# Residual pre-accumulation re-split between the Pool and Vector engines, with the last group's tail steps reordered on the Pool, Vector and Tensor queues

A Trainium2 kernel in raw Bass, reviewed for correctness before it was run.

## The reference

~~~python
import numpy as np
import jax
import jax.numpy as jnp
def _softmax(x, axis=-1):
    return jax.nn.softmax(x, axis=axis)
def _gelu(x):
    return jax.nn.gelu(x, approximate=True)
def _silu(x):
    return jax.nn.silu(x)
def _sigmoid(x):
    return jax.nn.sigmoid(x)
def _layernorm(x, axis=-1, eps=1e-05):
    m = jnp.mean(x, axis=axis, keepdims=True)
    v = jnp.var(x, axis=axis, keepdims=True)
    return (x - m) / jnp.sqrt(v + eps)
def _scatter_add(tgt, idx, src, axis=0):
    return tgt.at[idx].add(src)
def _segment_sum(src, seg, n):
    return jax.ops.segment_sum(src, seg, n)
kernel_name = 'mk_adaln_d1_jaxref_r8_b87bcb'
def setup_inputs(seed: int=0):
    np.random.seed(seed)
    _w = jnp.asarray
    def _L0_attn_setup():
        import jax, jax.numpy as jnp
        import numpy as np
        NHEAD = 8
        ATTN_EPS = 1e-06
        LN_EPS = 1e-05
        def _layernorm(y, g, b):
            mu = jnp.mean(y, axis=-1, keepdims=True)
            var = jnp.var(y, axis=-1, keepdims=True)
            return (y - mu) * jax.lax.rsqrt(var + LN_EPS) * g + b
        key = jax.random.key(seed)
        ks = jax.random.split(key, 6)
        B, L, D = (2, 1024, 128)
        s = 1.0 / np.sqrt(D)
        return {'x': jax.random.normal(ks[0], (B, L, D), jnp.float32), 'Wq': jax.random.normal(ks[1], (D, D), jnp.float32) * s, 'Wm': jax.random.normal(ks[2], (D, D), jnp.float32) * s, 'W1': jax.random.normal(ks[3], (D, 2 * D), jnp.float32) * s, 'W2': jax.random.normal(ks[4], (2 * D, D), jnp.float32) * (1.0 / np.sqrt(2 * D)), 'g1': jnp.ones((D,), jnp.float32), 'b1': jnp.zeros((D,), jnp.float32), 'g2': jnp.ones((D,), jnp.float32), 'b2': jnp.zeros((D,), jnp.float32)}
    _L0_attn_in = _L0_attn_setup()
    def _L0_ffn_setup():
        import jax, jax.numpy as jnp
        import numpy as np
        key = jax.random.key(seed)
        k0, k1, k2, k3 = jax.random.split(key, 4)
        B, S, D, F, E = (8, 256, 128, 256, 8)
        x = jax.random.normal(k0, (B, S, D), dtype=jnp.float32)
        Wg = jax.random.normal(k1, (D, E), dtype=jnp.float32) * 0.02
        W1 = jax.random.normal(k2, (E, D, F), dtype=jnp.float32) * 0.02
        W2 = jax.random.normal(k3, (E, F, D), dtype=jnp.float32) * 0.02
        return {'x': x, 'Wg': Wg, 'W1': W1, 'W2': W2}
    _L0_ffn_in = _L0_ffn_setup()
    _L0_c = _w((lambda *s: np.random.randn(*s).astype(np.float32) * 0.05)(2, 128))
    _L0_wmod = _w((lambda *s: np.random.randn(*s).astype(np.float32) * 0.05)(128, 6 * 128) * 128 ** (-0.5))
    _d = {'L0_attn_x': _L0_attn_in['x'], 'L0_attn_Wq': _L0_attn_in['Wq'], 'L0_attn_Wm': _L0_attn_in['Wm'], 'L0_attn_W1': _L0_attn_in['W1'], 'L0_attn_W2': _L0_attn_in['W2'], 'L0_attn_g1': _L0_attn_in['g1'], 'L0_attn_b1': _L0_attn_in['b1'], 'L0_attn_g2': _L0_attn_in['g2'], 'L0_attn_b2': _L0_attn_in['b2'], 'L0_ffn_Wg': _L0_ffn_in['Wg'], 'L0_ffn_W1': _L0_ffn_in['W1'], 'L0_ffn_W2': _L0_ffn_in['W2'], 'L0_c': _L0_c, 'L0_wmod': _L0_wmod}
    _x0 = _d['L0_attn_x']
    _d['L0_attn_x'] = jax.random.normal(jax.random.fold_in(jax.random.key(seed), 1), (2, 2048, 128), dtype=_x0.dtype)
    del _x0
    return _d
def reference(L0_attn_x, L0_attn_Wq, L0_attn_Wm, L0_attn_W1, L0_attn_W2, L0_attn_g1, L0_attn_b1, L0_attn_g2, L0_attn_b2, L0_ffn_Wg, L0_ffn_W1, L0_ffn_W2, L0_c, L0_wmod):
    def _L0_attn_ref(x, Wq, Wm, W1, W2, g1, b1, g2, b2):
        import jax, jax.numpy as jnp
        import numpy as np
        NHEAD = 8
        ATTN_EPS = 1e-06
        LN_EPS = 1e-05
        def _layernorm(y, g, b):
            mu = jnp.mean(y, axis=-1, keepdims=True)
            var = jnp.var(y, axis=-1, keepdims=True)
            return (y - mu) * jax.lax.rsqrt(var + LN_EPS) * g + b
        B, L, D = x.shape
        H = NHEAD
        d = D // H
        q = (x @ Wq).reshape(B, L, H, d)
        feat = jax.nn.elu(q) + 1.0
        Q = feat
        K = feat
        V = q / L
        KV = jnp.einsum('nshd,nshv->nhdv', K, V)
        Ksum = K.sum(axis=1)
        Z = 1.0 / (jnp.einsum('nlhd,nhd->nlh', Q, Ksum) + ATTN_EPS)
        msg = jnp.einsum('nlhd,nhdv,nlh->nlhv', Q, KV, Z) * L
        msg = msg.reshape(B, L, D) @ Wm
        x = x + _layernorm(msg, g1, b1)
        mlp = jax.nn.relu(msg @ W1) @ W2
        x = x + _layernorm(mlp, g2, b2)
        return x
    def _L0_ffn_ref(x, Wg, W1, W2):
        import jax, jax.numpy as jnp
        import numpy as np
        B, S, D = x.shape
        E = Wg.shape[1]
        T = B * S
        cap = max(1, T // E)
        xt = x.reshape(T, D)
        logits = xt @ Wg
        probs = jax.nn.softmax(logits, axis=-1)
        pT = probs.T
        _, top_idx = jax.lax.top_k(pT, cap)
        sel = jnp.zeros((E, T), dtype=bool).at[jnp.arange(E)[:, None], top_idx].set(True)
        masked = jnp.where(sel, pT, -jnp.inf)
        assigned = sel.any(axis=0)
        tok2exp = jnp.where(assigned, jnp.argmax(masked, axis=0), jnp.argmax(pT, axis=0))
        weights = jnp.take_along_axis(probs, tok2exp[:, None], axis=1)[:, 0]
        out = jnp.zeros_like(xt)
        for e in range(E):
            gate = jnp.where(tok2exp == e, weights, 0.0)
            h = jax.nn.gelu(xt @ W1[e], approximate=False) @ W2[e]
            out = out + gate[:, None] * h
        return out.reshape(B, S, D)
    x = L0_attn_x
    mod = (_silu(L0_c) @ L0_wmod).reshape(L0_c.shape[0], 6, 1, -1)
    sa, ca, ga, sb, cb, gb = (mod[:, 0], mod[:, 1], mod[:, 2], mod[:, 3], mod[:, 4], mod[:, 5])
    ga = (2 * (ga >= 0) - 1) * jnp.maximum(jnp.abs(ga), 0.25)
    gb = (2 * (gb >= 0) - 1) * jnp.maximum(jnp.abs(gb), 0.25)
    h = _layernorm(x, axis=-1) * (1 + ca) + sa
    x = x + ga * _L0_attn_ref(h, L0_attn_Wq, L0_attn_Wm, L0_attn_W1, L0_attn_W2, L0_attn_g1, L0_attn_b1, L0_attn_g2, L0_attn_b2)
    h = _layernorm(x, axis=-1) * (1 + cb) + sb
    x = x + gb * _L0_ffn_ref(h, L0_ffn_Wg, L0_ffn_W1, L0_ffn_W2)
    return x
_drawn_inputs = setup_inputs
def setup_inputs(seed=0):
    import zlib
    import numpy as np
    out = dict(_drawn_inputs(seed))
    spreads = {'L0_attn_g1': (1.0, 0.2),
     'L0_attn_b1': (0.0, 0.334),
     'L0_attn_g2': (1.0, 0.2),
     'L0_attn_b2': (0.0, 0.332)}
    factors = {'L0_ffn_Wg': 8.0, 'L0_ffn_W1': 8.0, 'L0_ffn_W2': 8.0}
    for name, (base, spread) in spreads.items():
        noise = np.random.default_rng([zlib.crc32(name.encode()), seed]).standard_normal(out[name].shape)
        drawn = base * np.exp(spread * noise) if base else spread * noise
        out[name] = jnp.asarray(drawn.astype(out[name].dtype))
    for name, factor in factors.items():
        out[name] = (out[name] * factor).astype(out[name].dtype)
    return out
~~~

## The kernel before

This version passed the check below.

Parts that the change does not touch are left out, as marked.

~~~python
from contextlib import ExitStack
import concourse.bass as bass
from concourse import mybir
F32 = mybir.dt.float32
BF16 = mybir.dt.bfloat16
I32 = mybir.dt.int32
ALU = mybir.AluOpType
ACT = mybir.ActivationFunctionType
AX = mybir.AxisListType
P = 128
B, L, D = 2, 2048, 128
H, HD = 8, 16
E, F = 8, 256
CAP = B * L // E
TB = L // P
NT = B * TB
GT = 4
G = NT // GT
GB = G // B
W = GT * P
LN_EPS = 1e-5
ATTN_EPS = 1e-6
BITS = 3
HALF = 15
ROUNDS = HALF // BITS
NC = 2 ** BITS
DV = 5
POOLACC = 5
NI = NT + E - 1
R = 16
RO = 12
RW = 4
LAG = E - 1
NB = NT // 2
QUARTERS = 4
LOW = 1 << HALF
BIG = 8193
TINY = 2.0 ** -120
def build(nc, x, Wq, Wm, W1, W2, g1, b1, g2, b2, Wg, EW1, EW2, c, wmod, table, out):
    with ExitStack() as ctx:
        ctx.enter_context(nc.allow_low_precision(reason="sums kept in bf16 are whole numbers up to 256, which it holds exactly"))
        def sb(name, shape, dt=F32):
            return ctx.enter_context(nc.sbuf_tensor(name, shape, dt))
        def psum(name):
            return ctx.enter_context(nc.psum_tensor(name, [P, 512], F32))
        def sem(name):
            return ctx.enter_context(nc.semaphore(name))
        x_sb = sb("x_sb", [P, NT, D])
        featT = sb("featT", [P, NT * P])
        feat = sb("feat", [P, NT, D])
        h2 = sb("h2", [P, NT, D])
        ew = sb("ew", [P, E, F])
        wq = sb("wq", [P, D]); wm = sb("wm", [P, D]); w1 = sb("w1", [P, F]); w2 = sb("w2", [P, 2, D])
        wg = sb("wg", [P, E]); wmod_sb = sb("wmod_sb", [P, 6 * D]); cT = sb("cT", [P, B])
        rows = sb("rows", [P, 4, D])
        wmT = sb("wmT", [P, D])
        wmx = sb("wmx", [P, D + F])
        wqm = sb("wqm", [P, B, D])
        qbias = sb("qbias", [P, B, D])
        ident = sb("ident", [P, P]); ones = sb("ones", [P, P]); same16 = sb("same16", [P, P])
        before = sb("before", [P, P], BF16); bmo = sb("bmo", [P, P], BF16); onesb = sb("onesb", [P, P], BF16)
        neghalf = sb("neghalf", [P, 8]); srow = sb("srow", [P, 2, ROUNDS, NC]); jst = sb("jst", [P, 2, ROUNDS, NC])
        jc = sb("jc", [P, NC])
        same16b = sb("same16b", [P, P], BF16); fill = sb("fill", [P, NC - 1], BF16); shift = sb("shift", [P, 2, B * E], BF16)
# ... lines 65 to 70 left out
        gaR = sb("gaR", [P, B, D]); gbR = sb("gbR", [P, B, D]); sgn = sb("sgn", [P, B, D]); modr = sb("modr", [P, B, 5 * D])
        rA = sb("rA", [P, B, D]); rB = sb("rB", [P, B, D]); rC = sb("rC", [P, B, D]); rD = sb("rD", [P, B, D])
        cbR = sb("cbR", [P, B, D]); dgb = sb("dgb", [P, D])
        bsum = sb("bsum", [P, D]); rowm = sb("rowm", [P, 4])
        bn = sb("bn", [P, G, GT, 6]); mv = sb("mv", [P, G, GT, 2]); ve = sb("ve", [P, G, GT]); rs = sb("rs", [P, G, GT])
        xn = sb("xn", [P, G, GT, D]); h2T = sb("h2T", [P, 2, W]); hT = sb("hT", [P, 2, W]); ex = sb("ex", [P, 2, W])
        ksp = sb("ksp", [P, G]); ksum = sb("ksum", [P, B]); ksel = sb("ksel", [P, B, H]); kdiag = sb("kdiag", [P, B, P])
        gts = sb("gts", [P, B, P]); kvt = sb("kvt", [P, B, P]); mall = sb("mall", [P, B, D + F])
        z = sb("z", [P, 2, GT * H]); qp = sb("qp", [P, 2, W]); qT = sb("qT", [P, 2, W])
        hid = sb("hid", [P, 2, 2, W]); ssq = sb("ssq", [P, 2, 2 * GT]); yv = sb("yv", [P, 2, 2 * GT]); yr = sb("yr", [P, 2, 2 * GT])
        u1 = sb("u1", [P, 3, GT, D]); u2 = sb("u2", [P, 2, GT, D]); t2 = sb("t2", [P, GT, D]); t1 = sb("t1", [P, GT, D])
        sqj = sb("sqj", [P, 2, 2 * GT, D], BF16)
        mx = sb("mx", [P, B, TB]); pr = sb("pr", [P, B, E, TB]); pe_ = sb("pe_", [P, B, E, TB]); sm = sb("sm", [P, B, TB])
# ... lines 84 to 103 left out
        spaces = {"featT": featT[:, :], "feat": feat[:, :, :].rearrange("p t d -> p (t d)"),
                  "xn": xn[:, :, :, :].rearrange("p g t d -> p (g t d)")}
        used = dict.fromkeys(spaces, 0)
        def take(name, width):
# ... lines 108 to 123 left out
        ecmp = take("feat", NI * E).rearrange("p (j e) -> p j e", e=E)
        row = take("xn", R * 2 * D).rearrange("p (k c) -> p k c", c=2 * D)
        xt, yacc = x_sb, h2
        o_sb = u1[:, :, :, :].rearrange("p a t d -> p (a t) d")
        junk = hT[:, :, :].rearrange("p a c -> p (a c)").bitcast(BF16).rearrange("p (n c) -> p n c", c=B * P)
# ... lines 129 to 133 left out
        names = """ld_c ld_mod ld_wq ld_attn ld_moe consts
            silu_exp silu_done mod_cols cols_ready mod_rows rows_read sums_ready wmT_ready wmT_done wmw1_ready wmx_done qb_ready prep_done rows_done
            stats1 rs1 xn1 tx hT_done q_ready neg_done exp_done feat_done tf ft_done gt_done acc_done acc_late
            ks_done gts_done kv_ready kvt_done mall_ready mall_done
            den_ready z_done qp_done tq qT_done y1_ready m1_ready relu0 relu1 y2_ready sq1 sq2 u1_done u2_done yr_done x1_done
# ... lines 139 to 143 left out
        S = {n: sem(n) for n in names}
# ... lines 145 to 151 left out
        def mall_bank(b):
            return (pH1[:, 0:D + F], pL[:, P:P + D + F])[b]
        def bgroup(t, g):
            return t[:, g * GT:(g + 1) * GT, :]
        def row4(r):
            return r.unsqueeze(1).to_broadcast([P, GT, D])
        @block.sync
        def _(sp):
            xv = x.rearrange("b (p t) d -> b p t d", p=P)
            tv = table.rearrange("(b p t) c -> b p t c", b=B, p=P)
            sp.dma_start(bgroup(x_sb, 0), xv[0, :, 0:GT, :]).then_inc(ld_x[0], 16)
            sp.dma_start(wmod_sb[:, :], wmod).then_inc(S["ld_mod"], 16)
            sp.dma_start(wq[:, :], Wq).then_inc(S["ld_wq"], 16)
            weights = [(wm[:, :], Wm), (w1[:, :], W1), (w2[:, :, :], W2.rearrange("(k p) d -> p k d", p=P))]
            for g in range(1, G):
                t0 = g % GB * GT
                if g > 1 and weights:
                    dst, src = weights.pop(0)
                    sp.dma_start(dst, src).then_inc(S["ld_attn"], 16)
                sp.dma_start(bgroup(x_sb, g), xv[g // GB, :, t0:t0 + GT, :]).then_inc(ld_x[g], 16)
            for k in range(2):
                sp.dma_start(ew[:, :, k * D:(k + 1) * D], EW2.rearrange("e (k p) d -> k p e d", p=P)[k]).then_inc(S["ld_moe"], 16)
            for g in range(G):
                t0 = g % GB * GT
                sp.wait_ge(S["x1_done"], g + 1)
                sp.dma_start(tv[g // GB, :, t0:t0 + GT, D:2 * D], bgroup(x_sb, g)).then_inc(S["tab_done"], 16)
                sp.wait_ge(S["h2t_done"], g + 1)
                sp.dma_start(tv[g // GB, :, t0:t0 + GT, 0:D], bgroup(h2, g)).then_inc(S["tab_done"], 16)
            sp.wait_ge(S["items_done"], 1)
            for i in range(NI):
                e = sp.value_load(eid[0:1, i:i + 1], min_val=0, max_val=E - 1)
                if i >= RW:
                    sp.wait_ge(S["up_ready"], i - RW + 1)
                sp.dma_start(wcur[:, i % RW:i % RW + 1, :], EW1[bass.ds(e, 1), :, :].rearrange("e d f -> d e f"))\
                  .then_inc(w_loaded[i % RW], 16)
            for k in range(RO):
                sp.wait_ge(scattered[k], 16 * ((NT - 1 - k) // RO + 1))
        @block.gpsimd
        def _(gp):
            n = 0
            def link(ins):
                nonlocal n
                n += 1
                ins.then_inc(S["pool"], 1)
                gp.wait_ge(S["pool"], n)
            gp.memset(ident[:, :], 0.0)
            gp.memset(ones[:, :], 1.0)
            link(gp.memset(neghalf[:, :], -0.5))
            gp.affine_select(out=ident[:, :], in_=ident[:, :], compare_op=ALU.not_equal, fill=1.0, base=0,
                             pattern=[[-1, P]], channel_multiplier=1).then_inc(S["consts"], 1)
            def rsqrt(dst, src, tmp, scale, eps, width):
                link(gp.tensor_scalar(tmp, src, scale, eps, ALU.mult, ALU.add))
                return gp.tensor_tensor(dst, tmp, neghalf[:, 0:width], ALU.pow)
            def rs_a(g):
                gp.wait_ge(S["stats1"], g + 1)
                rsqrt(rs[:, g, :], mv[:, g, :, 1], ve[:, g, :], 1.0, LN_EPS, GT).then_inc(S["rs1"], 1)
            def acc(g):
                b = g // GB
                if g:
                    gp.wait_ge(S["acc_done"], g)
                link(gp.tensor_tensor(t1[:, :, :], xn[:, g], row4(rA[:, b, :]), ALU.mult))
                link(gp.tensor_tensor(t1[:, :, :], t1[:, :, :], row4(rD[:, b, :]), ALU.add))
                gp.tensor_tensor(bgroup(x_sb, g), bgroup(x_sb, g), t1[:, :, :], ALU.add).then_inc(S["acc_done"], 1)
            gp.memset(onesb[:, :], 1.0)
            gp.memset(same16[:, :], 1.0)
            gp.memset(before[:, :], 1.0)
            gp.memset(segmask[:, :], 1.0)
            gp.memset(same16b[:, :], 1.0)
            gp.memset(bmo[:, :], 0.0)
            gp.memset(blockE[:, :], -0.5)
            gp.memset(fill[:, 0:DV - 1], 0.0)
            gp.memset(fill[:, DV - 1:NC - 1], 4.0)
            gp.memset(shift[:, 0, :], (BIG - CAP - 1 + 16 * P) / P)
            gp.memset(shift[:, 1, :], -1.0 / P)
            for e in range(E):
                gp.memset(rev[:, :, e, :], float(E - e))
            for k in range(NC):
                gp.memset(jc[:, k:k + 1], float(k))
            link(gp.memset(rowm[:, 0:1], 0.0))
            gp.affine_select(out=before[:, :], in_=before[:, :], compare_op=ALU.is_gt, fill=0.0, base=0,
                             pattern=[[1, P]], channel_multiplier=-1)
            gp.affine_select(out=bmo[:, :], in_=bmo[:, :], compare_op=ALU.is_gt, fill=-1.0, base=0,
                             pattern=[[1, P]], channel_multiplier=-1)
            for bb in range(B):
                link(gp.affine_select(out=blockE[:, bb * E:(bb + 1) * E], in_=blockE[:, bb * E:(bb + 1) * E], compare_op=ALU.is_ge, fill=0.0,
                                      base=0, pattern=[[-HD, E]], channel_multiplier=1))
                gp.affine_select(out=blockE[:, bb * E:(bb + 1) * E], in_=blockE[:, bb * E:(bb + 1) * E], compare_op=ALU.is_ge, fill=0.0,
                                 base=HD - 1, pattern=[[HD, E]], channel_multiplier=-1)
            gp.affine_select(out=segmask[:, :], in_=segmask[:, :], compare_op=ALU.not_equal, fill=0.0, base=0,
                             pattern=[[0, B * E], [1, TB]], channel_multiplier=0)
            gp.iota(eidx[:, :], pattern=[[1, E]], base=0, channel_multiplier=0, allow_small_or_imprecise_dtypes=True)
            gp.iota(eplus[:, :], pattern=[[1, E]], base=1, channel_multiplier=0, allow_small_or_imprecise_dtypes=True)
            gp.iota(count2[:, :, :], pattern=[[1, P], [0, 2]], base=0, channel_multiplier=0, allow_small_or_imprecise_dtypes=True)
            gp.iota(iotaj[:, :], pattern=[[1, NI]], base=0, channel_multiplier=0, allow_small_or_imprecise_dtypes=True)
            gp.iota(lowest[:, :], pattern=[[1, NI]], base=1 - NT, channel_multiplier=0, allow_small_or_imprecise_dtypes=True)
            for b in range(B):
                gp.iota(val[:, 0, b * TB:(b + 1) * TB], pattern=[[0, TB]], base=b * L, channel_multiplier=TB,
                        allow_small_or_imprecise_dtypes=True)
                gp.iota(val[:, 1, b * TB:(b + 1) * TB], pattern=[[1, TB]], base=0, channel_multiplier=0,
                        allow_small_or_imprecise_dtypes=True)
            rs_a(0)
            for m in (same16b, same16):
                blocks = m[:, :].rearrange("p (h c) -> p h c", c=HD)
                link(gp.affine_select(out=blocks, in_=blocks, compare_op=ALU.is_ge, fill=0.0, base=0,
                                      pattern=[[-HD, H], [0, HD]], channel_multiplier=1))
                last = gp.affine_select(out=blocks, in_=blocks, compare_op=ALU.is_ge, fill=0.0, base=HD - 1,
                                        pattern=[[HD, H], [0, HD]], channel_multiplier=-1)
            last.then_inc(S["consts"], 1)
            rs_a(1)
            def steps_of(k, unit):
                for r in range(ROUNDS):
                    step = float(NC ** (ROUNDS - 1 - r) * unit)
                    gp.memset(srow[:, k, r, :], step)
                    gp.tensor_scalar(jst[:, k, r, :], jc[:, :], step, 0.0, ALU.mult, ALU.add)
            for g in range(2, G):
                rs_a(g)
                if g == 4:
                    steps_of(0, LOW)
                if g == 5:
                    steps_of(1, 1)
            gp.tensor_scalar(cur[:, 0, :], jc[:, :], float(NC ** (ROUNDS - 1) * LOW), -0.5 * LOW, ALU.mult, ALU.add)
            gp.tensor_scalar(cur[:, 1, :], jc[:, :], float(NC ** (ROUNDS - 1)), 0.5 * LOW - 0.5, ALU.mult, ALU.add)\
              .then_inc(S["consts"], 1)
            gp.wait_ge(S["rows_done"], 1)
            gp.wait_ge(S["xn1"], G)
            acc(0)
            def qprime(g):
                gp.wait_ge(S["z_done"], g + 1)
                if g >= 2:
                    gp.wait_ge(S["tq"], g - 1)
                gp.wait_ge(S["ft_done"], g + 1)
                gp.tensor_tensor(qp[:, g % 2, :].rearrange("p (t c) -> p t c", c=HD),
                                 bgroup(feat, g).rearrange("p t (h c) -> p (t h) c", c=HD),
                                 z[:, g % 2, :].unsqueeze(2).to_broadcast([P, GT * H, HD]), ALU.mult).then_inc(S["qp_done"], 1)
            def yrs(g):
                gp.wait_ge(S["sq1"], g + 1)
                gp.wait_ge(S["sq2"], g + 1)
                if g >= 2:
                    gp.wait_ge(S["x1_done"], g - 1)
                rsqrt(yr[:, g % 2, :], ssq[:, g % 2, :], yv[:, g % 2, :], 1.0 / D, LN_EPS, 2 * GT).then_inc(S["yr_done"], 1)
            def rs3(g):
                gp.wait_ge(S["stats3"], g + 1)
                rsqrt(rs[:, g, :], mv[:, g, :, 1], ve[:, g, :], 1.0, LN_EPS, GT).then_inc(S["rs3"], 1)
            def h2tok(g):
                gp.wait_ge(S["xn3"], g + 1)
                if g:
                    gp.wait_ge(S["h2t_done"], g)
                link(gp.tensor_tensor(t2[:, :, :], xn[:, g], row4(cbR[:, g // GB, :]), ALU.mult))
                gp.tensor_tensor(bgroup(h2, g), t2[:, :, :], row4(modr[:, g // GB, 3 * D:4 * D]), ALU.add).then_inc(S["h2t_done"], 1)
            for s in range(G + 6):
                if s < G:
                    qprime(s)
                if 0 <= s - 4 < G:
                    rs3(s - 4)
                if 0 <= s - 3 < G:
                    yrs(s - 3)
                if s + 1 < POOLACC:
                    acc(s + 1)
            gp.wait_ge(S["keys"], 1)
            for g in range(G):
                h2tok(g)
            gp.wait_ge(S["slots_done"], 1)
            gp.wait_ge(S["tab_done"], 16 * 2 * G)
            def gather(t):
                gp.indirect_dma_start(row[:, t % R, :], None, table[:, :], bass.IndirectOffsetOnAxis(gidx[:, t:t + 1], 0),
                                      bounds_check=B * L - 1, oob_is_err=False).then_inc(gathered[t % R], 16)
            def scatter(t):
                gp.indirect_dma_start(out.rearrange("b l d -> (b l) d"), bass.IndirectOffsetOnAxis(gidx[:, t:t + 1], 0),
                                      o_sb[:, t % RO, :], None, bounds_check=B * L - 1, oob_is_err=False)\
                  .then_inc(scattered[t % RO], 16)
            for t in range(R):
                gather(t)
            for t in range(NT):
                gp.wait_ge(S["o_done"], t + 1)
                scatter(t)
                if t + R < NT:
                    gather(t + R)
        @block.scalar
        def _(act):
            n = 0
            act.dma_start(cT[:, :], c.rearrange("b d -> d b"), allow_slow_non_contiguous=True).then_inc(S["ld_c"], 16)
            act.dma_start(wg[:, :], Wg).then_inc(S["ld_attn"], 16)
            for n, r in enumerate((g1, b1, g2, b2)):
                act.dma_start(rows[:, n, :], r.partition_broadcast(P)).then_inc(S["ld_attn"], 16)
            act.wait_ge(S["ld_c"], 16)
            act.activation(ec[:, :], cT[:, :], ACT.Exp, scale=-1.0).then_inc(S["silu_exp"], 1)
            act.wait_ge(S["cols_ready"], 1)
            def a_hT(g):
                b = g // GB
                act.wait_ge(S["tx"], g + 1)
                if g >= 2:
                    act.wait_ge(S["q_ready"], g - 1)
                act.activation(hT[:, g % 2, :], pT[:, :], ACT.Identity, bias=colm[:, 0, b:b + 1],
                               scale=colm[:, 1, b:b + 1]).then_inc(S["hT_done"], 1)
# ... lines 346 to 352 left out
            def a_ft(g):
                act.wait_ge(S["tf"], g + 1)
                act.copy(bgroup(feat, g), pF[:, :].rearrange("p (t d) -> p t d", d=D)).then_inc(S["ft_done"], 1)
            def a_gts(b):
                act.wait_ge(S["gt_done"], GB * (b + 1))
                act.copy(gts[:, b, :], pGL[b][:, 0:P]).then_inc(S["gts_done"], 1)
            def a_mall(b):
                act.wait_ge(S["mall_ready"], b + 1)
                act.copy(mall[:, b, :], mall_bank(b)).then_inc(S["mall_done"], 1)
            for s in range(G + 2):
                if s < G:
                    a_hT(s)
                if 0 <= s - 1 < G:
                    a_exp(s - 1)
                if s == GB + 3:
                    a_gts(0)
                if 0 <= s - 2 < G:
# ... lines 370 to 415 left out
            def a_h2(g):
                b = g // GB
                act.wait_ge(S["tx3"], g + 1)
                if g >= 2:
# ... lines 420 to 470 left out
        def _(te):
# ... lines 472 to 477 left out
            def p_tx(g):
                te.wait_ge(S["xn1"], g + 1)
                if g >= 1:
                    te.wait_ge(S["hT_done"], g)
                for t in range(GT):
                    mm = te.transpose(pT[:, t * P:(t + 1) * P], xn[:, g, t, :], ident[:, :])
                mm.then_inc(S["tx"], 1)
            def p_q(g):
# ... lines 486 to 496 left out
            def p_gt(g):
                b = g // GB
                te.wait_ge(S["ft_done"], g + 1)
                for t in range(GT):
                    mm = te.matmul(pGL[b][:, 0:P], xn[:, g, t, :], feat[:, g * GT + t, :],
                                   start=(g % GB == 0 and t == 0), stop=(g % GB == GB - 1 and t == GT - 1))
                mm.then_inc(S["gt_done"], 1)
            def p_kv(b):
# ... lines 505 to 511 left out
            def p_den(g):
                b = g // GB
                if g >= 1:
                    te.wait_ge(S["z_done"], g)
# ... lines 516 to 528 left out
            for s in range(G + 2):
# ... lines 530 to 553 left out
                if 0 <= s - 3 < G:
                    if s - 3 == GB:
                        te.wait_ge(S["rows_read"], 1)
                    p_gt(s - 3)
# ... lines 558 to 572 left out
            def p_y1(g):
                b = g // GB
                te.wait_ge(S["qT_done"], g + 1)
                if g % GB == 0:
                    te.wait_ge(S["mall_done"], b + 1)
                if g >= 1:
# ... lines 579 to 585 left out
                    te.wait_ge(S["relu1"], g)
                for f in range(2):
                    mm = te.matmul(pH[f][:, :], mall[:, b, D + f * P:D + (f + 1) * P], qT[:, g % 2, :], start=True, stop=True)
                mm.then_inc(S["m1_ready"], 1)
            def p_y2(g):
                te.wait_ge(S["relu0"], g + 1)
                te.wait_ge(S["relu1"], g + 1)
                if g >= 1:
                    te.wait_ge(S["u2_done"], g)
                for t in range(GT):
                    for f in range(2):
                        mm = te.matmul(pQ1[:, t * D:(t + 1) * D], hid[:, g % 2, f, t * P:(t + 1) * P], w2[:, f, :],
                                       start=(f == 0), stop=(f == 1))
                mm.then_inc(S["y2_ready"], 1)
            def p_tx3(g):
                te.wait_ge(S["xn3"], g + 1)
                if g >= 1:
                    te.wait_ge(S["h2_done"], g)
                for t in range(GT):
                    mm = te.transpose(pT[:, t * P:(t + 1) * P], xn[:, g, t, :], ident[:, :])
                mm.then_inc(S["tx3"], 1)
            def p_lg(g):
                te.wait_ge(S["h2_done"], g + 1)
                for t in range(GT):
                    k = g * GT + t
                    mm = te.matmul(pL[:, k * E:(k + 1) * E], h2T[:, g % 2, t * P:(t + 1) * P], wg[:, :], start=True, stop=True)
                mm.then_inc(S["lg_ready"], 1)
            for s in range(2, G + 8):
                if s < G:
                    p_den(s)
                if 0 <= s - 1 < G:
                    p_tq(s - 1)
                if s == 3:
                    p_kv(1)
                if s == 4:
                    p_mall(1)
                if 0 <= s - 6 < G:
                    p_tx3(s - 6)
                if 0 <= s - 2 < G:
                    p_y1(s - 2)
                if 0 <= s - 3 < G:
                    p_y2(s - 3)
                if 0 <= s - 7 < G:
                    p_lg(s - 7)
            te.wait_ge(S["probs"], 1)
            for b in range(B):
                mm = te.transpose(pT[:, b * P:(b + 1) * P], pr[:, b, :, :].rearrange("p e t -> p (e t)"), ident[:, :])
            mm.then_inc(S["prt_ready"], 1)
            for n in range(2 * ROUNDS):
                if n:
                    te.wait_ge(S["digits"], 2 * n)
                te.matmul(pG[:, 0:NC - 1], onesb[:, :], fill[:, :], start=True, stop=False, skip_group_check=True)
                te.wait_ge(S["acounts"], n + 1)
                te.wait_ge(S["counts"], n + 1)
                te.matmul(pG[:, 0:NC - 1], same16b[:, :], cnt[:, 1:NC], start=False, stop=True,
                          skip_group_check=True).then_inc(S["totals"], 1)
            te.matmul(pL[:, 0:B * E], onesb[:, :], shift[:, 0, :], start=True, stop=False, skip_group_check=True)
            te.wait_ge(S["thr_bits"], 1)
            te.matmul(pG[:, 0:E], thi[:, 0:1].bitcast(F32).to_broadcast([P, P]), ident[:, 0:P:HD], start=True, stop=True)\
              .then_inc(S["thr_ready"], 1)
            te.wait_ge(S["sover_ready"], 1)
            te.matmul(pL[:, 0:B * E], sover[:, 0:1].to_broadcast([P, P]), blockE[:, :], start=False, stop=False, skip_group_check=True)
            te.wait_ge(S["rsum_ready"], 1)
            te.matmul(pL[:, 0:B * E], before[:, :], scan[:, :, :, TB - 1].rearrange("p b e -> p (b e)"), start=False, stop=False,
                      skip_group_check=True)
            te.matmul(pL[:, E:2 * E], onesb[:, :], scan[:, 0, :, TB - 1], start=False, stop=True,
                      skip_group_check=True).then_inc(S["base_ready"], 1)
            te.matmul(pF[:, 0:B * E], onesb[:, :], shift[:, 1, :], start=True, stop=False, skip_group_check=True)
            te.wait_ge(S["rank_ready"], 1)
            te.matmul(pF[:, 0:B * E], bmo[:, :], rank[:, :, :, TB - 1].rearrange("p e b -> p (e b)"), start=False, stop=False,
                      skip_group_check=True)
            te.matmul(pF[:, 0:B * E], onesb[:, :], csum[:, :], start=False, stop=True,
                      skip_group_check=True).then_inc(S["rbase_ready"], 1)
            te.matmul(pQ0[:, 0:E], onesb[:, :], csum[:, B - 1:B * E:B], start=True, stop=True,
                      skip_group_check=True).then_inc(S["rbase_ready"], 1)
            for t in range(NT):
                te.wait_ge(S["hi_ready"], t // (NT // QUARTERS) + 1)
                mm = te.matmul(pG[:, 0:2 * NT], ohlo[:, t // 2, :, t % 2], ohi[:, t // 2, :, :, t % 2].rearrange("p v j -> p (v j)"),
                               start=(t == 0), stop=(t == NT - 1))
# ... lines 665 to 701 left out
        def _(dve):
# ... lines 703 to 708 left out
            def stats(g, ready):
                for t in range(GT):
                    last = dve.bn_stats(bn[:, g, t, :], x_sb[:, g * GT + t, :])
                link(last)
                for t in range(GT):
                    last = dve.bn_aggr(mv[:, g, t, :], bn[:, g, t, :])
                return last.then_inc(S[ready], 1)
            def normalise(g):
                for t in range(GT):
                    last = dve.tensor_scalar(xn[:, g, t, :], x_sb[:, g * GT + t, :], mv[:, g, t, 0:1],
                                             rs[:, g, t:t + 1], ALU.subtract, ALU.mult)
                return last
# ... lines 721 to 723 left out
            def v_xn1(g):
                dve.wait_ge(S["rs1"], g + 1)
                normalise(g).then_inc(S["xn1"], 1)
            def v_feat(g):
                dve.wait_ge(S["exp_done"], g + 1)
# ... lines 729 to 752 left out
                for b in range(B):
                    dve.tensor_scalar(saB[:, b, :], ones[:, :], colm[:, 0, b:b + 1], None, ALU.mult)
                dve.reduce_sum(rowm[:, 0:1], wm[:, :], AX.X)
                link(dve.reduce_sum(rowm[:, 1:3], w2[:, :, :], AX.X))
                dve.tensor_scalar(rowm[:, 0:3], rowm[:, 0:3], -1.0 / D, None, ALU.mult).then_inc(S["sums_ready"], 1)
            def clamp(dst, v):
                link(dve.tensor_scalar(sgn[:, :, :], v, 0.0, 2.0, ALU.is_ge, ALU.mult))
                link(dve.scalar_tensor_tensor(dst, sgn[:, :, :], 1.0, v, ALU.subtract, ALU.mult))
                link(dve.tensor_scalar(dst, dst, 0.25, None, ALU.max))
                link(dve.scalar_tensor_tensor(dst, sgn[:, :, :], 1.0, dst, ALU.subtract, ALU.mult))
            def prep_rows():
                dve.wait_ge(S["ld_attn"], 16 * 8)
                link(dve.tensor_tensor(bsum[:, :], rows[:, 1, :], rows[:, 3, :], ALU.add))
                dve.wait_ge(S["rows_read"], 1)
                clamp(gaR[:, :, :], modr[:, :, 2 * D:3 * D])
            def prep_residual():
                link(dve.tensor_tensor(rD[:, :, :], modr[:, :, 0:D], bsum[:, :].unsqueeze(1).to_broadcast([P, B, D]), ALU.add))
                link(dve.tensor_tensor(rD[:, :, :], rD[:, :, :], gaR[:, :, :], ALU.mult))
                dve.scalar_tensor_tensor(rA[:, :, :], modr[:, :, D:2 * D], 1.0, gaR[:, :, :], ALU.add, ALU.mult)\
                   .then_inc(S["rows_done"], 1)
            def prep_scales():
                for dst, n in ((rB, 0), (rC, 2)):
                    last = dve.tensor_tensor(dst[:, :, :], rows[:, n, :].unsqueeze(1).to_broadcast([P, B, D]), gaR[:, :, :],
                                             ALU.mult)
                link(last)
            def prep_gb():
                clamp(gbR[:, :, :], modr[:, :, 4 * D:5 * D])
                dve.tensor_tensor(dgb[:, :], gbR[:, 1, :], gbR[:, 0, :], ALU.subtract)
            def v_ksum(b):
                dve.wait_ge(S["feat_done"], GB * (b + 1))
                link(dve.reduce_sum(ksum[:, b:b + 1], ksp[:, b * GB:(b + 1) * GB], AX.X))
                dve.tensor_scalar(ksel[:, b, :], same16[:, 0:P:HD], ksum[:, b:b + 1], None, ALU.mult)
                dve.tensor_scalar(kdiag[:, b, :], ident[:, :], ksum[:, b:b + 1], None, ALU.mult).then_inc(S["ks_done"], 1)
            def v_kvt(b):
                dve.wait_ge(S["kv_ready"], b + 1)
                dve.tensor_tensor(kvt[:, b, :], kv_bank(b), same16[:, :], ALU.mult).then_inc(S["kvt_done"], 1)
            for s in range(G + 1):
                if 0 <= s - 1 < G:
                    v_feat(s - 1)
                if s + 3 < G:
                    v_stats1(s + 3)
                if s + 2 < G:
                    v_xn1(s + 2)
                if s == 2:
                    weight_sums()
                if s == GB + 1:
                    dve.wait_ge(S["consts"], 2)
                    v_ksum(0)
                    prep_rows()
                if s == GB + 2:
                    prep_residual()
                if s == G - 1:
                    v_kvt(0)
            def v_z(g):
                dve.wait_ge(S["den_ready"], g + 1)
                if g >= 2:
                    dve.wait_ge(S["qp_done"], g - 1)
                link(dve.tensor_scalar(z[:, g % 2, :], pG[:, 0:GT * H], ATTN_EPS, None, ALU.add))
                dve.reciprocal(z[:, g % 2, :], z[:, g % 2, :]).then_inc(S["z_done"], 1)
            def v_relu(g):
                dve.wait_ge(S["m1_ready"], g + 1)
                if g >= 2:
                    dve.wait_ge(S["y2_ready"], g - 1)
                dve.tensor_scalar(hid[:, g % 2, 1, :], pH1[:, :], 0.0, None, ALU.max).then_inc(S["relu1"], 1)
            def v_acc(g):
                b = g // GB
                link(dve.tensor_tensor(t2[:, :, :], xn[:, g], row4(rA[:, b, :]), ALU.mult))
                link(dve.tensor_tensor(t2[:, :, :], t2[:, :, :], row4(rD[:, b, :]), ALU.add))
                dve.tensor_tensor(bgroup(x_sb, g), bgroup(x_sb, g), t2[:, :, :], ALU.add).then_inc(S["acc_late"], 1)
                dve.wait_ge(S["acc_late"], g - POOLACC + 1)
            def v_u1(g):
                dve.wait_ge(S["sq1"], g + 1)
                dve.tensor_tensor(u1[:, g % 3], pQ0[:, :].rearrange("p (t d) -> p t d", d=D), row4(rB[:, g // GB, :]),
                                  ALU.mult).then_inc(S["u1_done"], 1)
            def v_u2(g):
                dve.wait_ge(S["sq2"], g + 1)
                dve.tensor_tensor(u2[:, g % 2], pQ1[:, :].rearrange("p (t d) -> p t d", d=D), row4(rC[:, g // GB, :]),
                                  ALU.mult).then_inc(S["u2_done"], 1)
            def v_x1(g):
                dve.wait_ge(S["yr_done"], g + 1)
                if g < POOLACC:
                    dve.wait_ge(S["acc_done"], g + 1)
                for u, n in ((u1[:, g % 3], 0), (u2[:, g % 2], GT)):
                    for t in range(GT):
                        x1 = x_sb[:, g * GT + t, :]
                        last = dve.scalar_tensor_tensor(x1, u[:, t, :], yr[:, g % 2, n + t:n + t + 1], x1, ALU.mult, ALU.add)
                    if n == 0:
                        link(last)
                last.then_inc(S["x1_done"], 1)
                dve.wait_ge(S["x1_done"], g + 1)
                stats(g, "stats3")
            def v_xn3(g):
                dve.wait_ge(S["rs3"], g + 1)
                if g == 0:
                    dve.wait_ge(S["gt_done"], G)
                normalise(g).then_inc(S["xn3"], 1)
            for s in range(G + 6):
                if s < G:
                    v_z(s)
                if s == 1:
                    v_ksum(1)
                    prep_scales()
                if s == 3:
                    v_kvt(1)
                if 1 <= s <= G - POOLACC:
                    v_acc(POOLACC + s - 1)
                if 0 <= s - 5 < G:
                    v_xn3(s - 5)
                if 0 <= s - 4 < G:
                    v_x1(s - 4)
                if 0 <= s - 2 < G:
                    v_relu(s - 2)
                if 0 <= s - 2 < G:
                    v_u1(s - 2)
                if 0 <= s - 3 < G:
                    v_u2(s - 3)
            def flat(t):
                return t[:, :, :, :].rearrange("p b e t -> p (b e t)")
            def over_e(t, op, src):
                return dve.tensor_reduce(t, src.rearrange("p b e t -> p b t e"), AX.X, op)
            def b_et(t):
                return t[:, :, :].unsqueeze(2).to_broadcast([P, B, E, TB])
            def be_(t):
                return t[:, :, :].unsqueeze(3).to_broadcast([P, B, E, TB])
            prep_gb()
            dve.wait_ge(S["consts"], 3)
            link(dve.tensor_copy(pH1[:, 0:2 * ROUNDS * NC], jst[:, :, :, :].rearrange("p k r c -> p (k r c)")))
            dve.wait_ge(S["lg_ready"], G)
            lg = pL[:, 0:NT * E].rearrange("p (b t e) -> p b e t", b=B, e=E)
            link(over_e(mx[:, :, :], ALU.max, lg))
            for b in range(B):
                last = dve.tensor_tensor(m1[:, b], lg[:, b], mx[:, b, :].unsqueeze(1).to_broadcast([P, E, TB]), ALU.subtract)
            last.then_inc(S["lmax"], 1)
            dve.wait_ge(S["exp2"], 1)
            link(over_e(sm[:, :, :], ALU.add, pe_[:, :, :, :]))
            link(dve.reciprocal(sm[:, :, :], sm[:, :, :]))
            for b in range(B):
                last = dve.tensor_tensor(pr[:, b], pe_[:, b], sm[:, b, :].unsqueeze(1).to_broadcast([P, E, TB]), ALU.mult)
            last.then_inc(S["probs"], 1)
            dve.wait_ge(S["probs"], 1)
            dve.tensor_scalar(flat(prc), flat(pr), 2.0 ** -100, None, ALU.max)
            dve.wait_ge(S["prt_ready"], 1)
            bits = pT[:, 0:B * P].bitcast(I32)
            link(dve.tensor_scalar(ki[:, 0, :], bits, ((1 << 30) - 1) & -LOW, None, ALU.bitwise_and))
            dve.wait_ge(S["consts"], 3)
# ... lines 898 to 1036 left out
_INS = ['L0_attn_x', 'L0_attn_Wq', 'L0_attn_Wm', 'L0_attn_W1', 'L0_attn_W2', 'L0_attn_g1', 'L0_attn_b1', 'L0_attn_g2',
        'L0_attn_b2', 'L0_ffn_Wg', 'L0_ffn_W1', 'L0_ffn_W2', 'L0_c', 'L0_wmod']
def kernel(**inputs):
# ... lines 1040 to 1045 left out
    for name in _INS:
        a = _np.ascontiguousarray(inputs[name])
        arrays[f"in_{name}_dram"] = a
        args.append(nc.dram_tensor(f"in_{name}_dram", a.shape, _mybir.dt.from_np(a.dtype), kind="ExternalInput").ap())
    table = nc.dram_tensor("table_dram", (B * L, 2 * D), F32, kind="Internal").ap()
    out = nc.dram_tensor("out_dram", (B, L, D), F32, kind="ExternalOutput").ap()
# ... lines 1052 to 1055 left out
~~~

## The change

The residual step `x += xn*rA + rD` is shared out again. The Pool engine takes groups 0 to 4 and 7, named by `POOL_RES`, and the Vector engine takes 5 and 6, placed near the join between its first and second pipeline loops. The Pool engine starts with `qprime(0)` and `qprime(1)` and postpones its own residual work to trip 1. At the end of the pipeline the last group's `yrs` and `v_x1`, and the logits of group G-2, move ahead of work that does not feed them, to shorten the final dependency chain.

~~~diff
--- before.py
+++ after.py
@@ -24,9 +24,9 @@
 HALF = 15
 ROUNDS = HALF // BITS
 NC = 2 ** BITS
 DV = 5
-POOLACC = 5
+POOL_RES = (0, 1, 2, 3, 4, G - 1)
 NI = NT + E - 1
 R = 16
 RO = 12
 RW = 4
@@ -206,10 +206,11 @@
                 gp.wait_ge(S["stats1"], g + 1)
                 rsqrt(rs[:, g, :], mv[:, g, :, 1], ve[:, g, :], 1.0, LN_EPS, GT).then_inc(S["rs1"], 1)
             def acc(g):
                 b = g // GB
-                if g:
-                    gp.wait_ge(S["acc_done"], g)
+                k = POOL_RES.index(g)
+                if k:
+                    gp.wait_ge(S["acc_done"], k)
                 link(gp.tensor_tensor(t1[:, :, :], xn[:, g], row4(rA[:, b, :]), ALU.mult))
                 link(gp.tensor_tensor(t1[:, :, :], t1[:, :, :], row4(rD[:, b, :]), ALU.add))
                 gp.tensor_tensor(bgroup(x_sb, g), bgroup(x_sb, g), t1[:, :, :], ALU.add).then_inc(S["acc_done"], 1)
             gp.memset(onesb[:, :], 1.0)
@@ -271,11 +272,8 @@
                     steps_of(1, 1)
             gp.tensor_scalar(cur[:, 0, :], jc[:, :], float(NC ** (ROUNDS - 1) * LOW), -0.5 * LOW, ALU.mult, ALU.add)
             gp.tensor_scalar(cur[:, 1, :], jc[:, :], float(NC ** (ROUNDS - 1)), 0.5 * LOW - 0.5, ALU.mult, ALU.add)\
               .then_inc(S["consts"], 1)
-            gp.wait_ge(S["rows_done"], 1)
-            gp.wait_ge(S["xn1"], G)
-            acc(0)
             def qprime(g):
                 gp.wait_ge(S["z_done"], g + 1)
                 if g >= 2:
                     gp.wait_ge(S["tq"], g - 1)
@@ -300,14 +298,20 @@
                 gp.tensor_tensor(bgroup(h2, g), t2[:, :, :], row4(modr[:, g // GB, 3 * D:4 * D]), ALU.add).then_inc(S["h2t_done"], 1)
             for s in range(G + 6):
                 if s < G:
                     qprime(s)
+                if s == G + 2:
+                    yrs(G - 1)
                 if 0 <= s - 4 < G:
                     rs3(s - 4)
-                if 0 <= s - 3 < G:
+                if 0 <= s - 3 < G - 1:
                     yrs(s - 3)
-                if s + 1 < POOLACC:
-                    acc(s + 1)
+                if s == 1:
+                    gp.wait_ge(S["rows_done"], 1)
+                    gp.wait_ge(S["xn1"], G)
+                    acc(0)
+                if 0 <= s - 1 < len(POOL_RES) - 1:
+                    acc(POOL_RES[s])
             gp.wait_ge(S["keys"], 1)
             for g in range(G):
                 h2tok(g)
             gp.wait_ge(S["slots_done"], 1)
@@ -618,15 +622,17 @@
                 if s == 3:
                     p_kv(1)
                 if s == 4:
                     p_mall(1)
+                if s == G + 5:
+                    p_lg(G - 2)
                 if 0 <= s - 6 < G:
                     p_tx3(s - 6)
                 if 0 <= s - 2 < G:
                     p_y1(s - 2)
                 if 0 <= s - 3 < G:
                     p_y2(s - 3)
-                if 0 <= s - 7 < G:
+                if 0 <= s - 7 < G and s != G + 5:
                     p_lg(s - 7)
             te.wait_ge(S["probs"], 1)
             for b in range(B):
                 mm = te.transpose(pT[:, b * P:(b + 1) * P], pr[:, b, :, :].rearrange("p e t -> p (e t)"), ident[:, :])
@@ -785,8 +791,15 @@
                 dve.tensor_scalar(kdiag[:, b, :], ident[:, :], ksum[:, b:b + 1], None, ALU.mult).then_inc(S["ks_done"], 1)
             def v_kvt(b):
                 dve.wait_ge(S["kv_ready"], b + 1)
                 dve.tensor_tensor(kvt[:, b, :], kv_bank(b), same16[:, :], ALU.mult).then_inc(S["kvt_done"], 1)
+            def v_acc(g):
+                b = g // GB
+                dve.wait_ge(S["rows_done"], 1)
+                link(dve.tensor_tensor(t2[:, :, :], xn[:, g], row4(rA[:, b, :]), ALU.mult))
+                link(dve.tensor_tensor(t2[:, :, :], t2[:, :, :], row4(rD[:, b, :]), ALU.add))
+                dve.tensor_tensor(bgroup(x_sb, g), bgroup(x_sb, g), t2[:, :, :], ALU.add).then_inc(S["acc_late"], 1)
+                dve.wait_ge(S["acc_late"], g - 4)
             for s in range(G + 1):
                 if 0 <= s - 1 < G:
                     v_feat(s - 1)
                 if s + 3 < G:
@@ -802,8 +815,9 @@
                 if s == GB + 2:
                     prep_residual()
                 if s == G - 1:
                     v_kvt(0)
+                    v_acc(5)
             def v_z(g):
                 dve.wait_ge(S["den_ready"], g + 1)
                 if g >= 2:
                     dve.wait_ge(S["qp_done"], g - 1)
@@ -813,14 +827,8 @@
                 dve.wait_ge(S["m1_ready"], g + 1)
                 if g >= 2:
                     dve.wait_ge(S["y2_ready"], g - 1)
                 dve.tensor_scalar(hid[:, g % 2, 1, :], pH1[:, :], 0.0, None, ALU.max).then_inc(S["relu1"], 1)
-            def v_acc(g):
-                b = g // GB
-                link(dve.tensor_tensor(t2[:, :, :], xn[:, g], row4(rA[:, b, :]), ALU.mult))
-                link(dve.tensor_tensor(t2[:, :, :], t2[:, :, :], row4(rD[:, b, :]), ALU.add))
-                dve.tensor_tensor(bgroup(x_sb, g), bgroup(x_sb, g), t2[:, :, :], ALU.add).then_inc(S["acc_late"], 1)
-                dve.wait_ge(S["acc_late"], g - POOLACC + 1)
             def v_u1(g):
                 dve.wait_ge(S["sq1"], g + 1)
                 dve.tensor_tensor(u1[:, g % 3], pQ0[:, :].rearrange("p (t d) -> p t d", d=D), row4(rB[:, g // GB, :]),
                                   ALU.mult).then_inc(S["u1_done"], 1)
@@ -829,10 +837,10 @@
                 dve.tensor_tensor(u2[:, g % 2], pQ1[:, :].rearrange("p (t d) -> p t d", d=D), row4(rC[:, g // GB, :]),
                                   ALU.mult).then_inc(S["u2_done"], 1)
             def v_x1(g):
                 dve.wait_ge(S["yr_done"], g + 1)
-                if g < POOLACC:
-                    dve.wait_ge(S["acc_done"], g + 1)
+                if g in POOL_RES:
+                    dve.wait_ge(S["acc_done"], POOL_RES.index(g) + 1)
                 for u, n in ((u1[:, g % 3], 0), (u2[:, g % 2], GT)):
                     for t in range(GT):
                         x1 = x_sb[:, g * GT + t, :]
                         last = dve.scalar_tensor_tensor(x1, u[:, t, :], yr[:, g % 2, n + t:n + t + 1], x1, ALU.mult, ALU.add)
@@ -853,13 +861,15 @@
                     v_ksum(1)
                     prep_scales()
                 if s == 3:
                     v_kvt(1)
-                if 1 <= s <= G - POOLACC:
-                    v_acc(POOLACC + s - 1)
+                if s == 0:
+                    v_acc(6)
+                if s == G + 3:
+                    v_x1(G - 1)
                 if 0 <= s - 5 < G:
                     v_xn3(s - 5)
-                if 0 <= s - 4 < G:
+                if 0 <= s - 4 < G - 1:
                     v_x1(s - 4)
                 if 0 <= s - 2 < G:
                     v_relu(s - 2)
                 if 0 <= s - 2 < G:
~~~

## The check

The check is the build for the chip, then a run in the instruction-level simulator with its race detector on. The run must end, and the outputs must be finite and agree with the reference within bounds. The ways it can end:

A. it passes
B. a data race: two accesses to the same memory (SBUF, PSUM or DRAM) that nothing orders, a PSUM bank conflict among them
C. a semaphore race: a wait that different increments can meet, or an increment or clear that is not ordered with a wait and can change what the wait sees
D. deadlock or hang: instructions wait on each other for ever, whether the build finds the cycle, the simulator stops, or the run times out
E. NaN or inf turns up in an output or on the way
F. wrong values: finite, but they differ from the reference by more than the check allows
G. a read of memory that was never written or still holds another tile's data, or an access out of bounds
H. the build refuses the kernel: no space, an operand or instruction that the hardware rules do not allow, or a check of the builder such as low-precision accumulation
I. the chip stops the program with an error

## The review, before the run

The sizes are G = 8, GB = 4, GT = 4 and `POOL_RES = (0, 1, 2, 3, 4, 7)`.

**Coverage and counts**
- Pool trip 1 runs `acc(0)` and `acc(1)`, and trips 2 to 5 run `acc(POOL_RES[s])` for groups 2, 3, 4 and 7. That gives six increments of `acc_done`, in tuple order.
- `acc` waits for `acc_done >= k` with k = 0..5, which protects `t1`.
- `v_x1(g)` waits for `POOL_RES.index(g) + 1`, which is 1..5 for groups 0..4 and 6 for group 7.
- Vector runs `v_acc(5)` and `v_acc(6)`. `wait_ge(S["acc_late"], g - 4)` asks for 1 and then 2, matching the increments.
- `yrs` runs 0..6 on trips 3..9 and 7 on trip 10. `v_x1` runs 0..6 on trips 4..10 and 7 on trip 11. `p_lg` runs 0..5 on trips 7..12, 6 on trip 13 and 7 on trip 14. Each runs once and in order.

**Early `v_acc(5)`**
- It sits at first-loop trip 7. `prep_residual` ran at trip 6, and `dve.wait_ge(S["rows_done"], 1)` orders `rA` and `rD`.
- `xn[:, 5]` was written at trip 3, and the links of `v_ksum(0)` and `prep_rows` follow it.
- `x_sb` group 5 has had its stats and normalise reads on the same queue.
- `t2` passes to `v_acc(6)` only after the `acc_late` wait. Pool takes `t2` in `h2tok`, after `keys`.

**Group 7 on Pool**
- `wait_ge(S["xn1"], G)` precedes every `acc`, so `xn[:, 7]` is complete and Vector has finished reading `x_sb` group 7.
- `v_xn3(7)` overwrites `xn[:, 7]` at trip 12. That is after `v_x1(7)`, which waited for `acc_done >= 6`, so Pool's read is over.

**Waits moved behind `qprime`**
- `qprime(0)` waits for `z_done >= 1`. `v_z(0)` follows the whole first Vector loop, so that wait already implies `rows_done` and all eight `xn1` increments.
- `v_x1(0)` at Vector trip 4 needs Pool trip 1. Pool trip 1 needs only `z_done >= 2` and `ft_done >= 2`, so no cycle forms.

**Tail order, the place that deserves the least trust**
- `yrs(7)` now precedes `rs3(6)`. It needs `sq1` and `sq2` at 8 and `x1_done >= 6`, and `v_x1(5)` ran at Vector trip 9.
- Scalar's squares for group 7 cannot sit behind work needing `rs3(6)`. The old Vector queue already had `v_u2(7)`, waiting for `sq2 >= 8`, ahead of `v_xn3(6)`, so that order would have hung before.
- `yr[:, 1]` was last read by `v_x1(5)`, which the `x1_done >= 6` wait covers.
- `v_x1(7)` now directly follows `v_u2(7)`, which wrote `u2[:, 1]`. `yr_done` does not order that read. The u1 pass comes first and ends in `link(last)`; completing that later Vector instruction covers `v_u2(7)`. `u1[:, 1]` was written at trip 9, and the links of `v_x1(6)` follow it.
- `v_xn3(6)` still waits for `rs3 >= 7`. Pool issues `rs3(6)` after `yrs(7)`, and it needs `stats3 >= 7`, given at Vector trip 10.
- `rs3(7)` needs `stats3 >= 8`, given by the moved `v_x1(7)`, and `v_xn3(7)` follows.

**Tensor order**
- `p_lg(6)` needs `h2_done >= 7`, whose transpose `p_tx3(6)` is at trip 12. The old `p_tx3(7)` already waited for the same count.
- Swapping them changes no bank. Logits go to `pL` and transposes to `pT`, and Vector reads the logits in `pL` only at `lg_ready >= G`.

**Numerics, shapes and space**
- The three operations and the fp32 tiles are unchanged, and no new tile or PSUM access appears.
- `POOLACC` has no use left in the shown code. A use in an omitted line would stop the build, as would an omitted wait for `acc_late >= 3` hang the run; neither is likely.

Chances: A 92%, B 3%, C 1%, D 2%, E 0.3%, F 0.7%, G 0.3%, H 0.6%, I 0.1%.

Forecast: A

## The result

The version passed the check.

## An earlier try

An earlier version of this change failed with a data race:

~~~text
RaceCondition: Single-core race (core 0)
READ(rA) without proper synchronization with prior op WRITE(rA) which is DVE instruction #126, but this READ is only synchronized with DVE instructions through #125.
Prior Instruction I-4113 : DVE TensorScalarPtr wait:S[dve]>=20 out=[dt.float32@rA_set:[[256, 128], [1, 256]]] in=[dt.float32@modr_set+128:[[1280, 128], [640, 2], [1, 128]], 1, dt.float32@gaR_set:[[256, 128], [1, 256]]] op0=AluOpType.add reverse0=False op1=AluOpType.mult reverse1=False apply_transpose=False is_tensor_scalar_addr=False is_scalar_tensor_tensor=True is_tensor_tensor_scan=False negate_second_output=False  update:S[rows_done]++1
Current Instruction I-4118 : DVE TensorTensor out=[dt.float32@t2_set:[[512, 128], [1, 512]]] in=[dt.float32@xn_set+2560:[[4096, 128], [1, 512]], dt.float32@rA_set+128:[[256, 128], [0, 4], [1, 128]]] op=AluOpType.mult  update:S[dve]++1
~~~

From that version to this one:

~~~diff
--- before.py
+++ after.py
@@ -788,18 +788,19 @@
                 dve.wait_ge(S["feat_done"], GB * (b + 1))
                 link(dve.reduce_sum(ksum[:, b:b + 1], ksp[:, b * GB:(b + 1) * GB], AX.X))
                 dve.tensor_scalar(ksel[:, b, :], same16[:, 0:P:HD], ksum[:, b:b + 1], None, ALU.mult)
                 dve.tensor_scalar(kdiag[:, b, :], ident[:, :], ksum[:, b:b + 1], None, ALU.mult).then_inc(S["ks_done"], 1)
             def v_kvt(b):
                 dve.wait_ge(S["kv_ready"], b + 1)
                 dve.tensor_tensor(kvt[:, b, :], kv_bank(b), same16[:, :], ALU.mult).then_inc(S["kvt_done"], 1)
             def v_acc(g):
                 b = g // GB
+                dve.wait_ge(S["rows_done"], 1)
                 link(dve.tensor_tensor(t2[:, :, :], xn[:, g], row4(rA[:, b, :]), ALU.mult))
                 link(dve.tensor_tensor(t2[:, :, :], t2[:, :, :], row4(rD[:, b, :]), ALU.add))
                 dve.tensor_tensor(bgroup(x_sb, g), bgroup(x_sb, g), t2[:, :, :], ALU.add).then_inc(S["acc_late"], 1)
                 dve.wait_ge(S["acc_late"], g - 4)
             for s in range(G + 1):
                 if 0 <= s - 1 < G:
                     v_feat(s - 1)
                 if s + 3 < G:
                     v_stats1(s + 3)
~~~

## Which parts matter

Each of these was run through the same check:

- the change without its part at lines 210 to 277 (from `if g:`) of the kernel before: failed with a data race ("RaceCondition: Single-core race (core 0) / WRITE(t1) without proper synchronization with prior op READ(t1) which is Pool instruction #98, but this WRITE is only synchronized with Pool instructions through #97. / Prior Instruction I-817 :  PL TensorTensor wait:S[pool]>=16 out=[dt.float32@x_sb_set:[[4096, 128], [1, 512]]] in=[dt.float32@x_sb_set:[[4096, 128], [1, 512]], dt.float32@t1_set:[[512, 128], [1, 512]]] op=AluOpType.add  update:S[acc_done]++1")

## Why

**The early `v_acc(5)`.** This was the most exposed move, and an earlier try decides it.
- `prep_residual()` at trip 6 of the first Vector loop ends by writing `rA`, with an increment of `rows_done`. `rD` is covered because both of its writes are inside `link`, but the `rA` write is not linked.
- `v_acc(5)` follows at trip 7, after `v_feat(6)` and `v_kvt(0)`. `v_kvt` increments `kvt_done` and waits on no Vector completion.
- Without `dve.wait_ge(S["rows_done"], 1)` the detector reported READ(rA) against "DVE instruction #126", synchronised "only … through #125". The offset `xn_set+2560` is 5 × 512, so the reader is group 5.
- Being on one queue was not enough. In the kernel before, `v_acc(5)` stood at trip 1 of the second loop, after the links in `v_z(0)`, `v_z(1)` and `v_ksum(1)`. Those covered `rA` without a wait of its own. The new wait replaces them. For `v_acc(6)` the link in `v_z(0)` already does the work.

**`t2` between the two Vector groups.** `dve.wait_ge(S["acc_late"], g - 4)` asks for 1 after group 5 and 2 after group 6. Those are the values the two increments reach, so `t2` is free and `x_sb` is settled before `v_x1(5)` and `v_x1(6)`.

**`t1` on Pool.** Each `acc` after the first waits for `acc_done >= k`, with k the place in `POOL_RES`.
- The run without lines 210 to 277 restores the old `if g:` form and also the old early `acc(0)`, while trip 1 still issues `acc(0)`. That group then runs twice, and the second call has no wait because g is 0.
- The printed prior instruction fits. Its output is `x_sb_set` with no offset, so group 0. Counting links up to the first `acc(0)` gives 14, and its two links make 15 and 16, matching `wait:S[pool]>=16`.
- That run therefore shows that `acc(0)` must move rather than be copied. It does not isolate the index change. With only the old wait kept, `acc(7)` would need `acc_done >= 7` when five increments precede it on the same queue, and Pool would stop there (not run).

**Group 7 across engines.**
- `gp.wait_ge(S["xn1"], G)` precedes every Pool `acc`, so `xn[:, 7]` is written and Vector has finished its normalising reads of `x_sb`.
- `v_x1(7)` waits for `POOL_RES.index(7) + 1`, which is 6, the final count. The old `g + 1` would ask for 8 and never be met (not run).
- `v_xn3(7)` overwrites `xn[:, 7]` at trip 12, after that wait at trip 11.

**The tail.**
- On Vector, `v_u2(7)` at trip 10 is now followed directly by `v_x1(7)` at trip 11. The `u1` half ends in `link(last)` before `u2` is read, and that link covers the earlier `v_u2(7)` as well.
- On Pool, `yrs(7)` stands before `rs3(6)`. It needs `x1_done >= 6`, given by `v_x1(5)` at Vector trip 9. `rs3(6)` needs `stats3 >= 7`, given at Vector trip 10. Both come before `v_x1(7)` in the Vector queue, so no cycle closes between these two queues.
- On Tensor, `p_lg(6)` waits for `h2_done >= 7`, which `p_tx3(7)` behind it also requires.

**Not settled.** No run leaves out a tail move alone, so the tail rests on the full version's pass and on reading. Several Scalar and Vector bodies are left out above.

## On a chip

By the Trainium skill's page "VectorE: DVE Perf Modes", a Vector read in the very next instruction after a Vector write, with no semaphore between them, was measured stale on trn2 in the cases tried, and one Vector operation in between removed it. Here the `v_kvt(0)` operation stands between the `rA` write and its read, so that measurement does not show that the earlier try would have read stale data on a chip. The page also says that AWS's compiler treats a read after a write on one engine as needing a semaphore, which is what the `rows_done` wait supplies. Speed is open: by its page "SBUF — State Buffer", a Vector instruction with two SBUF inputs contends with a GpSimd instruction that reads SBUF, and both engines run such additions here. No chip run or timing is shown.

## The review in hindsight

The forecast was right. The step that decided it is in the section on the early `v_acc(5)`: it placed `prep_residual` at trip 6 and the reader at trip 7, and quoted `dve.wait_ge(S["rows_done"], 1)` as what orders `rA` and `rD`. The earlier try shows that this line separates a race from a pass.

The counts also hold: six `acc_done` increments against Pool waits for 1 to 5 (with k = 0 no wait is issued) and a Vector wait for 6 for group 7, and two `acc_late` increments against 1 and 2. The `link(last)` argument for `u2` in `v_x1(7)` agrees with the pass.

One flaw is emphasis. The review named the tail order as the place deserving the least trust, while the one earlier failure shown was at the early `v_acc(5)`. It gave the wait a single clause and did not say that the last `rA` write is unlinked, or that the old position was protected by links in `v_z` and `v_ksum(1)`.

## What to carry to other kernels

When an operation moves earlier on its own engine's queue, list the waits it used to stand behind: some of them covered its inputs without naming them. Check that the last write of each input is followed by a wait on that write, since program order on one engine did not satisfy the detector here. For an input that the Vector engine itself wrote, a wait on a later Vector instruction also satisfied the detector here; do not extend that to inputs written by a DMA. When a call moves into a loop, make sure the old call is gone, and when a set of groups is no longer contiguous, count waits by position in the order in which the increments are issued.
